# A change to a kernel

A Trainium2 kernel in raw Bass. Each change is traced through the code before it is run; then its result is given, and at the end why.

## The inputs

The reference program's inputs, by name, type and shape:

~~~text
x: float32 [2, 512, 128]
cond_1024: float32 [2, 128]
L0_cond_weight: float32 [128, 128]
L0_attn_w_qkv: float32 [384, 128]
L0_attn_w_out: float32 [128, 128]
L0_cond2_W_router: float32 [8, 256]
L0_cond2_router_bias: float32 [8]
L0_cond2_s_w1: float32 [2, 256, 128]
L0_cond2_s_w3: float32 [2, 256, 128]
L0_cond2_s_w2: float32 [2, 128, 256]
L0_cond2_r_w1: float32 [8, 128, 128]
L0_cond2_r_w2: float32 [8, 128, 128]
L0_ffn_W1: float32 [128, 32]
L0_ffn_b1: float32 [32]
L0_ffn_W2: float32 [32, 8]
L0_ffn_b2: float32 [8]
L0_ffn_Wa: float32 [8, 128, 512]
L0_ffn_Wb: float32 [8, 512, 128]
~~~

## The kernel

This version passes the check below. Parts that the changes do not touch are left out, as marked.

~~~python
import numpy as np
from contextlib import ExitStack
import concourse.bass as bass
from concourse import mybir
ALU = mybir.AluOpType
ACT = mybir.ActivationFunctionType
AX = mybir.AxisListType
F32 = mybir.dt.float32
F32R = mybir.dt.float32r
BF16 = mybir.dt.bfloat16
U32 = mybir.dt.uint32
P = 128
B, S, D = 2, 512, 128
NT = B * S
H, HD = 16, 8
HG = 4
NG = H // HG
GROUPS = B * NG
KB = S // P
VC = 2 * HD
MXU = 12
STU = 6
BIG = -1.0e30
BANK = 512
EXPERTS, SHARED, HID_S, HID_R = 8, 2, 256, 128
ZONES, TOPZ, DFF, RH = 8, 3, 512, 32
MX_UNITS = [(0, (0, 1)), (0, (2, 3)), (1, (0, 1)), (1, (2, 3))] + \
           [(qb, (j,)) for qb in (2, 3) for j in range(HG)]
SH_UNITS = SHARED * HID_S // P
EXP_UNITS = SH_UNITS + EXPERTS
ZM = DFF // P
FFN_UNITS = TOPZ * ZM
E_TOTAL = B * EXP_UNITS
STEPS = B * TOPZ
UNITS = [u for b in range(B) for u in
         [("shared", b, i) for i in range(SH_UNITS)] + [("routed", b, e) for e in range(EXPERTS)]] + \
        [("zone", b, i) for b in range(B) for i in range(FFN_UNITS)]
N_UNITS = len(UNITS)
RING = 3
LO_POOL = range(SH_UNITS, EXP_UNITS + SH_UNITS)
LAG = 3
ZSLOTS = 4
UP_COLS = SHARED * 2 * HID_S + EXPERTS * HID_R
DN_COLS = (SH_UNITS + EXPERTS) * D
C_SEL, C_ID, C_MASK, C_ONE, C_SELE = 0, 512, 640, 768, 1024
C_END = C_SELE + EXPERTS * P
W_OUT, W_R, W_RT, W_RB, W_IOTA, W_Z1, W_Z2, W_B1, W_B2, W_ID = 0, 128, 136, 168, 176, 184, 216, 224, 225, 233
W_END = W_ID + P
def f32_of(ap):
    return ap.bitcast(F32)
def spread(units, others):
    total = sum(c for c, _ in others)
    order, done, k = [], 0.0, 0
    for cost, what in others:
        while k < len(units) and done >= k * total / len(units):
            order.append(units[k])
            k += 1
        order.append(what)
        done += cost
    return order + units[k:]
def program(nc, io, scratch, out):
    ctx = ExitStack()
    with ctx:
        def sb(name, shape, dt=F32):
            return ctx.enter_context(nc.sbuf_tensor("t_" + name, shape, dt))
        def sem(name):
            return ctx.enter_context(nc.semaphore(name))
        psum = ctx.enter_context(nc.psum_tensor("psum", [P, 8, BANK], F32))
        MX, ST, PV, QM = psum[:, 0:2, :], psum[:, 2:6, :], psum[:, 6, :], psum[:, 7, :]
        OUT, MISC = psum[:, 7, :], psum[:, 6, :]
        cond = sb("cond", [P, B])
        ys = sb("ys", [P, B])
        ys_sq = sb("ys_sq", [P, B])
        dvar = sb("dvar", [P, B])
        dexp = sb("dexp", [P, B])
        dinv = sb("dinv", [P, B])
        w_cond_sq = sb("w_cond_sq", [P, D])
        xT = sb("xT", [P, NT])
        small = sb("small", [P, W_END])
        sel = sb("sel", [P, NG, 4, P], F32R)
        ident_r = sb("ident_r", [P, P], F32R)
        ident_b = sb("ident_b", [P, P], BF16)
        mask_b = sb("mask_b", [P, P], BF16)
        qk_hi = sb("qk_hi", [P, 2, S], F32R)
        q_mov = sb("q_mov", [P, 2, S], F32R)
        stacked = sb("stacked", [P, 2 * GROUPS, S], F32R)
        v_all = sb("v_all", [P, (GROUPS * KB * HG + 1) * VC])
        q_pad = [sb(f"q_pad{s}", [P, HG, S], F32R) for s in range(2)]
        k_pad = [sb(f"k_pad{s}", [P, HG, S], F32R) for s in range(2)]
        neg_max = [sb(f"neg_max{s}", [P, KB, HG]) for s in range(2)]
        max_pad = [sb(f"max_pad{s}", [P, KB, HG, 32], BF16) for s in range(2)]
        probs = [sb(f"probs{s}", [P, 3, HG, BANK]) for s in range(2)]
        o_sb = [sb(f"o_sb{s}", [P, S]) for s in range(2)]
        packed_out = sb("packed_out", [P, S])
        packed_sum = sb("packed_sum", [P, S])
        x1 = sb("x1", [P, NT])
        raw = sb("raw", [P, UP_COLS + DN_COLS])
        up_hi = sb("up_hi", [P, UP_COLS], F32R)
        up_lo = sb("up_lo", [P, UP_COLS], F32R)
        dn_hi = sb("dn_hi", [P, DN_COLS], F32R)
        dn_lo = sb("dn_lo", [P, DN_COLS], F32R)
        p0 = probs[0][:].rearrange("p c j k -> p (c j k)")
        p1 = probs[1][:].rearrange("p c j k -> p (c j) k")
        cos_t, sin_t = p0[:, 0:S], p0[:, S:2 * S]
        w_qkv, w_rot = p0[:, 2 * S:2 * S + 3 * D], p0[:, 3 * S:3 * S + 2 * D]
        w_cond = p0[:, 3 * S + 2 * D:3 * S + 3 * D]
        consts = p0[:, 4 * S:4 * S + C_END]
        xs, xc = p1[:, 0:2, :], p1[:, 2:4, :]
        rope_c, rope_s, roped = p1[:, 4:6, :], p1[:, 6:8, :], p1[:, 8:10, :]
        qk_lo = q_mov
        flat = [t[:].rearrange("p c j k -> p (c j) k") for t in probs]
        zone_a, x12, y = flat[0][:, 0:8, :], flat[0][:, 8:10, :], flat[0][:, 10:12, :]
        zone_b, x2 = flat[1][:, 0:8, :], flat[1][:, 8:10, :]
        x1_hi, x1_lo = stacked[:, 0:2, :], stacked[:, 2:4, :]
        x2_hi, x2_lo = stacked[:, 4:6, :], stacked[:, 6:8, :]
        zone_w = [stacked[:, 8:12, :], stacked[:, 12:16, :], k_pad[0][:], k_pad[1][:]]
        h_hi = [q_pad[0][:, r, :] for r in range(RING)]
        h_lo = [q_pad[1][:, r, :] for r in range(RING)]
        gates_t = [q_pad[b][:, RING, :] for b in range(B)]
        sel_e = sel[:].rearrange("p g t m -> p (g t) m")[:, 0:EXPERTS, :]
        act_out = [raw[:, r * S:(r + 1) * S] for r in range(RING)]
        hidden = [raw[:, (RING + r) * S:(RING + r + 1) * S] for r in range(RING)]
        silu = raw[:, 2 * RING * S:(2 * RING + 1) * S]
        temb = sb("temb", [P, B, P])
        shape_g = [P, B, KB, EXPERTS]
        e_neg, e_one, sig, rank = (sb(x, shape_g) for x in ("e_neg", "e_one", "sig", "rank"))
        top = sb("top", [P, B, KB, 8])
        top_i = sb("top_i", [P, B, KB, 8], U32)
        top_f = sb("top_f", [P, B, KB, 2])
        eq0, eq1, chosen, s_sel = (sb(x, shape_g) for x in ("eq0", "eq1", "chosen", "s_sel"))
        denom, okay, denom_e, inv_d, scale_s, scale_c = (
            sb(x, [P, B, KB]) for x in ("denom", "okay", "denom_e", "inv_d", "scale_s", "scale_c"))
        part_s, part_c, gate = (sb(x, shape_g) for x in ("part_s", "part_c", "gate"))
        gate_hl = sb("gate_hl", [P, B, KB, 2 * EXPERTS])
        euler = sb("euler", [P, KB, EXPERTS])
        pooled = sb("pooled", [P, B])
# ... lines 137 to 173 left out
        def cols(b):
            return slice(b * S, (b + 1) * S)
        def up_cols(kind, i):
            if kind == "shared":
                e, m = divmod(i, HID_S // P)
                return [(2 * e + t) * HID_S + m * P for t in range(2)]
            return [SHARED * 2 * HID_S + i * P]
        def dn_col(kind, i):
            return i * D if kind == "shared" else (SH_UNITS + i) * D
        def pair_of(i):
            r = 0 if i < SH_UNITS else i % RING
            return psum[:, 2 * r:2 * r + 2, :]
        def run(extras, i):
            for what in extras.get(i, []):
                what()
        @block.sync
        def _(sp):
            sp.dma_start(cond[:], io["condT"]).then_inc(ld_cond, 16)
            sp.dma_start(w_cond, io["L0_cond_weight"]).then_inc(ld_cond, 16)
            sp.dma_start(xT[:, cols(0)], io["xT"][:, cols(0)]).then_inc(ld_cond, 16)
            sp.dma_start(w_qkv, io["w_qkvT"]).then_inc(ld_proj, 16)
            sp.dma_start(w_rot, io["w_rotT"]).then_inc(ld_proj, 16)
            sp.dma_start(p0[:, 0:2 * S], io["rotary"]).then_inc(ld_rot, 16)
            sp.dma_start(consts, io["consts"]).then_inc(ld_const, 16)
            sp.dma_start(xT[:, cols(1)], io["xT"][:, cols(1)]).then_inc(ld_x1, 16)
            sp.dma_start(raw[:], io["experts"]).then_inc(ld_raw, 16)
            sp.dma_start(small[:], io["small"]).then_inc(ld_small, 16)
            def pad_q(n):
                s = n % 2
                sp.wait_ge(rep_copied, 2 * n + 1)
                if n >= 2:
                    sp.wait_ge(mx_full, (n - 1) * MXU)
                for j in range(HG):
                    q = slice(32 * j, 32 * j + 32)
                    sp.dma_start(f32_of(q_pad[s][q, j, :]), f32_of(stacked[q, 2 * n, :])).then_inc(q_padded[s], 16)
            def pad_k(n):
                s = n % 2
                sp.wait_ge(rep_copied, 2 * n + 2)
                if n >= 2:
                    sp.wait_ge(st_full, (n - 1) * STU)
                for j in range(HG):
                    q = slice(32 * j, 32 * j + 32)
                    sp.dma_start(f32_of(k_pad[s][q, j, :]), f32_of(stacked[q, 2 * n + 1, :])).then_inc(k_padded[s], 16)
            def store_sums(n):
                sp.wait_ge(pv_copied, n + 1)
                sp.dma_start(scratch[n], o_sb[n % 2][:]).then_inc(stored[n % 2], 16)
# ... lines 220 to 226 left out
            for n in range(GROUPS):
# ... lines 228 to 232 left out
                if n % NG == NG - 1:
# ... lines 234 to 240 left out
                    for dst, r0 in ((packed_sum, HD), (packed_out, 0)):
                        sp.dma_start(dst[:], rows[:, r0:r0 + HD, :]).then_inc(packed, 16)
            sp.wait_ge(pv_full, GROUPS)
            for lo in range(0, ZONES, 4):
                sp.dma_start(zone_a[:, lo:lo + 4, :],
                             io["L0_ffn_Wa"][lo:lo + 4].rearrange("e p f -> p e f")).then_inc(ld_zones, 16)
                sp.dma_start(zone_b[:, lo:lo + 4, :].rearrange("p e (m d) -> p e m d", m=ZM),
                             io["L0_ffn_Wb"][lo:lo + 4].rearrange("e (m p) d -> p e m d", p=P)).then_inc(ld_zones, 16)
            for b in range(B):
                sp.wait_ge(y_ready, b + 1)
                sp.dma_start(out[:, cols(b)], y[:, b, :]).then_inc(stored_y, 16)
            sp.wait_ge(stored_y, 16 * B)
        @block.gpsimd
        def _(pool):
            G = nc.gpsimd
            for s in range(2):
                last = G.memset(max_pad[s][:], 0.0)
            last.then_inc(pads_early, 1)
            G.memset(f32_of(sel[:]), 0.0).then_inc(sel_zero, 1)
            G.memset(dexp[:], -0.5).then_inc(sq_ready, 1)
            pool.wait_ge(ld_cond, 48)
            G.tensor_tensor(w_cond_sq[:], w_cond, w_cond, ALU.mult).then_inc(sq_ready, 1)
            pool.wait_ge(sq_ready, 2)
            pool.wait_ge(dvar_ready, 1)
            G.tensor_tensor(dinv[:], dvar[:], dexp[:], ALU.pow).then_inc(dinv_ready, 1)
            G.memset(f32_of(k_pad[0][:]), 0.0)
            G.memset(v_all[:], 1.0).then_inc(v_ones, 1)
            G.memset(f32_of(q_pad[1][:]), 0.0)
            G.memset(f32_of(k_pad[1][:]), 0.0).then_inc(pads_zero, 1)
            G.memset(ones_row[:], 1.0)
            G.memset(euler[:], float(np.e)).then_inc(euler_ready, 1)
            chunks = [(up_hi, up_lo, c, c) for c in range(0, UP_COLS, S)] + \
                     [(dn_hi, dn_lo, c, UP_COLS + c) for c in range(0, DN_COLS, S)]
            def split(k):
                hi, lo, c, at = chunks[k]
                if k == 0:
                    pool.wait_ge(ld_raw, 16)
                G.tensor_copy(hi[:, c:c + S], raw[:, at:at + S]).then_inc(w_hi, 1)
                pool.wait_ge(w_hi, k + 1)
                G.tensor_tensor(lo[:, c:c + S], raw[:, at:at + S], f32_of(hi[:, c:c + S]),
                                ALU.subtract).then_inc(w_lo, 1)
            split(0)
            for i in range(2):
                pool.wait_ge(rope_ready, 4 + 2 * i + 2)
                pool.wait_ge(lo_ready, 2)
                G.tensor_tensor(roped[:, i, :], rope_c[:, i, :], rope_s[:, i, :], ALU.add).then_inc(roped_ready, 1)
            for i in range(2):
                pool.wait_ge(hi_ready, 2 + i + 1)
                pool.wait_ge(rep_ready, 2 * NG)
                G.tensor_tensor(qk_lo[:, i, :], roped[:, i, :], f32_of(qk_hi[:, i, :]),
                                ALU.subtract).then_inc(lo_ready, 1)
            next_split = 1
            pool.wait_ge(rep_ready, 2 * GROUPS)
            G.memset(f32_of(sel_e), 0.0).then_inc(sele_zero, 1)
            for n in range(GROUPS):
                for c in range(3):
                    pool.wait_ge(exp_done, STU * n + 2 * c + 2)
                    for o in ((0,) if c < 2 else (0, 3 * P)):
                        tri = probs[n % 2][:, c, :, o:o + P]
                        last = G.affine_select(out=tri, in_=tri, compare_op=ALU.is_ge, fill=0.0, base=0,
                                               pattern=[[0, HG], [1, P]], channel_multiplier=-1)
                    last.then_inc(masked, 1)
                    if c == 2 and next_split < len(chunks):
                        split(next_split)
                        next_split += 1
                if n == GROUPS - 2:
                    for b in range(B):
                        pool.wait_ge(mx_full, GROUPS * MXU)
                        G.memset(f32_of(gates_t[b]), 0.0).then_inc(gates_zero, 1)
            for i in LO_POOL:
# ... lines 311 to 313 left out
                G.tensor_tensor(h_lo[i % RING], hidden[i % RING], f32_of(h_hi[i % RING]),
                                ALU.subtract).then_inc(lo_done, 1)
            for b in range(B):
                pool.wait_ge(x1_ready, b + 1)
                pool.wait_ge(x2_ready, b + 1)
                G.tensor_tensor(x12[:, b, :], x1[:, cols(b)], x2[:, b, :], ALU.add).then_inc(x12_ready, 1)
                pool.wait_ge(z_diff, b + 1)
                G.tensor_tensor(zexp[:, b, :], euler[0:1, 0, 0:TOPZ], zdiff[:, b, :], ALU.pow).then_inc(z_exp, 1)
                for k in range(TOPZ):
# ... lines 323 to 326 left out
                    G.tensor_tensor(w[:, 1, :], zone_a[:, bass.ds(zone, 1), :], f32_of(w[:, 0, :]),
                                    ALU.subtract).then_inc(a_lo, 1)
                    pool.wait_ge(z_all, b + 1)
                    G.tensor_tensor(w[:, 2, :], zone_b[:, bass.ds(zone, 1), :],
                                    zw_all[:, b, k:k + 1].broadcast_to([P, DFF]), ALU.mult).then_inc(b_hi, 1)
        @block.vector
        def _(dve):
            V = nc.vector
            V.memset(f32_of(q_pad[0][:]), 0.0).then_inc(pad0_zero, 1)
            dve.wait_ge(ld_cond, 48)
            V.tensor_scalar(ys[:], cond[:], float(np.float32(1.0) / np.sqrt(np.float32(D))), None,
                            ALU.mult).then_inc(ys_ready, 1)
            dve.wait_ge(ys_ready, 1)
            V.tensor_scalar(xs[:, 0, :], xT[:, cols(0)], ys[:, 0:1], None, ALU.mult).then_inc(xs_ready, 1)
            V.tensor_tensor(ys_sq[:], ys[:], ys[:], ALU.mult).then_inc(ys_ready, 1)
            dve.wait_ge(dsum_ready, 1)
            V.tensor_scalar(dvar[:], QM[:, 0:B], 1e-8, None, ALU.add).then_inc(dvar_ready, 1)
            dve.wait_ge(dinv_ready, 1)
            def modulate(b):
                dve.wait_ge(cond_ready, b + 1)
                V.tensor_scalar(xc[:, b, :], psum[:, 6 + b, :], dinv[:, b:b + 1], None, ALU.mult).then_inc(xc_ready, 1)
            def rotate(b, i):
                dve.wait_ge(qk_ready, 2 * b + i + 1)
                if b:
                    dve.wait_ge(roped_ready, i + 1)
                V.tensor_tensor(rope_c[:, i, :], ST[:, 2 * i, :], cos_t, ALU.mult).then_inc(rope_ready, 1)
                V.tensor_tensor(rope_s[:, i, :], ST[:, 2 * i + 1, :], sin_t, ALU.mult).then_inc(rope_ready, 1)
            def reduce_max(n, u):
                s = n % 2
                qb, heads = MX_UNITS[u]
                width = P * (qb + 1)
                dve.wait_ge(mx_full, MXU * n + u + 1)
                src = MX[:, u % 2, :]
                if len(heads) == 2:
                    src = src.rearrange("p (h k) -> p h k", h=2)
                    out_ = neg_max[s][:, qb, heads[0]:heads[0] + 2]
                    V.tensor_reduce(out_, src[:, :, 0:width], AX.X, ALU.max, negate=True).then_inc(mx_reduced, 1)
                else:
                    out_ = neg_max[s][:, qb, heads[0]:heads[0] + 1]
                    V.tensor_reduce(out_, src[:, 0:width], AX.X, ALU.max, negate=True).then_inc(mx_reduced, 1)
            def place_max(n):
                s = n % 2
                dve.wait_ge(mx_reduced, MXU * (n + 1))
                if n >= 2:
                    dve.wait_ge(qm_full, n - 1)
                else:
                    dve.wait_ge(pads_early, 1)
                V.tensor_copy(max_pad[s][:, :, :, 0], neg_max[s][:]).then_inc(mhi_ready, 1)
                dve.wait_ge(mhi_ready, n + 1)
                V.tensor_tensor(max_pad[s][:, :, :, 1], neg_max[s][:], max_pad[s][:, :, :, 0],
                                ALU.subtract).then_inc(m_ready, 1)
            modulate(0)
            dve.wait_ge(ld_rot, 16)
            for i in range(2):
                rotate(0, i)
                dve.wait_ge(rope_ready, 2 * i + 2)
                V.tensor_tensor(roped[:, i, :], rope_c[:, i, :], rope_s[:, i, :], ALU.add).then_inc(roped_ready, 1)
                if i == 0:
                    dve.wait_ge(ld_x1, 16)
                    V.tensor_scalar(xs[:, 1, :], xT[:, cols(1)], ys[:, 1:2], None, ALU.mult).then_inc(xs_ready, 1)
                dve.wait_ge(hi_ready, i + 1)
                V.tensor_tensor(qk_lo[:, i, :], roped[:, i, :], f32_of(qk_hi[:, i, :]),
                                ALU.subtract).then_inc(lo_ready, 1)
            modulate(1)
            for n in range(2):
# ... lines 392 to 396 left out
            def normalise(b, part, parts):
                c = slice(part * S // parts, (part + 1) * S // parts)
                dve.wait_ge(packed, 32 * (b + 1))
                done = b * P + (part + 1) * P // parts
                V.reciprocal(packed_sum[:, c], packed_sum[:, c]).then_inc(inv_ready, P // parts)
                if part == parts - 1:
                    dve.wait_ge(inv_ready, done)
                    V.tensor_tensor(packed_out[:], packed_out[:], packed_sum[:], ALU.mult).then_inc(onorm_ready, 1)
            def residual(b):
                dve.wait_ge(proj_ready, b + 1)
                bank = psum[:, 0, :] if b == 0 else MISC
                V.tensor_tensor(x1[:, cols(b)], bank, xT[:, cols(b)], ALU.add).then_inc(x1_ready, 1)
            def x1_low(b):
                dve.wait_ge(x1_hi_ready, b + 1)
                V.tensor_tensor(x1_lo[:, b, :], x1[:, cols(b)], f32_of(x1_hi[:, b, :]),
                                ALU.subtract).then_inc(x1_lo_ready, 1)
            steps = [0]
            def step(ins):
                steps[0] += 1
                ins.then_inc(gate_step, 1)
                dve.wait_ge(gate_step, steps[0])
# ... lines 418 to 457 left out
            def zstep(ins):
                zsteps[0] += 1
                ins.then_inc(z_step, 1)
                dve.wait_ge(z_step, zsteps[0])
            def choose_zones(b):
                dve.wait_ge(z_logit, b + 1)
                zstep(V.tensor_tensor(zl[:, b, :], MISC[0:1, 72:80], small[0:1, W_B2:W_B2 + ZONES], ALU.add))
                zstep(V.max(ztop[:, b, :], zl[:, b, :]))
                V.max_index(zidx[:, b, :], ztop[:, b, :], zl[:, b, :])
                V.tensor_scalar(zdiff[:, b, :], ztop[:, b, 0:TOPZ], ztop[:, b, 0:1], None,
                                ALU.subtract).then_inc(z_diff, 1)
            def weigh_zones(b):
                dve.wait_ge(z_exp, b + 1)
                zstep(V.tensor_reduce(zsum[:, b:b + 1], zexp[:, b, :], AX.X, ALU.add))
                zstep(V.reciprocal(zinv[:, b:b + 1], zsum[:, b:b + 1]))
                V.tensor_scalar(zw[:, b, :], zexp[:, b, :], zinv[:, b:b + 1], None, ALU.mult).then_inc(z_w, 1)
            def spread_weights(b):
                dve.wait_ge(z_bc, b + 1)
                V.tensor_copy(zw_all[:, b, :], MISC[:, 80:80 + TOPZ]).then_inc(z_all, 1)
            def zone_b_low(z):
                b, k = divmod(z, TOPZ)
                w = zone_w[z % ZSLOTS]
                dve.wait_ge(z_diff, b + 1)
                zone = V.value_load(zidx[0:1, b, k:k + 1], min_val=0, max_val=ZONES - 1)
                dve.wait_ge(b_hi, z + 1)
                V.scalar_tensor_tensor(w[:, 3, :], zone_b[:, bass.ds(zone, 1), :], zw_all[:, b, k:k + 1],
                                       f32_of(w[:, 2, :]), ALU.mult, ALU.subtract).then_inc(b_lo, 1)
            n_silu = [0]
            def finish_hidden(i):
# ... lines 487 to 495 left out
                if kind == "shared":
                    if i:
                        dve.wait_ge(h_ready, i)
                    V.scalar_tensor_tensor(silu, act_out[r], 1.0, pair[:, 0, :], ALU.add,
                                           ALU.mult).then_inc(silu_done, 1)
                    n_silu[0] += 1
                    dve.wait_ge(silu_done, n_silu[0])
                    V.tensor_tensor(hidden[r], silu, pair[:, 1, :], ALU.mult).then_inc(h_ready, 1)
                else:
                    V.tensor_tensor(hidden[r], act_out[r], pair[:, 1, :], ALU.mult).then_inc(h_ready, 1)
            def hidden_lo(i):
                r = i % RING
                src_ = act_out[r] if UNITS[i][0] == "zone" else hidden[r]
                if i in LO_POOL:
                    return
                dve.wait_ge(hi_done, i + 1)
                if i == LO_POOL.stop:
                    dve.wait_ge(lo_done, i)
                if i >= RING:
                    dve.wait_ge(down_done, i - RING + 1)
                V.tensor_tensor(h_lo[r], src_, f32_of(h_hi[r]), ALU.subtract).then_inc(lo_done, 1)
            def x2_low(b):
                dve.wait_ge(x2_hi_ready, b + 1)
                V.tensor_tensor(x2_lo[:, b, :], x2[:, b, :], f32_of(x2_hi[:, b, :]),
                                ALU.subtract).then_inc(x2_lo_ready, 1)
            def add_residual(b):
                dve.wait_ge(down_done, E_TOTAL + (b + 1) * FFN_UNITS)
                dve.wait_ge(x12_ready, b + 1)
                V.tensor_tensor(y[:, b, :], OUT, x12[:, b, :], ALU.add).then_inc(y_ready, 1)
            for n in range(2, GROUPS):
                for u in range(MXU):
                    reduce_max(n, u)
                    if n == GROUPS - 1 and u % 3 != 2:
                        normalise(0, u // 3 * 2 + u % 3, 8)
                place_max(n)
            dve.wait_ge(ld_small, 16)
            for b in range(B):
                V.tensor_copy(temb[:, b, :], cond[:, b:b + 1].broadcast_to([P, P])).then_inc(temb_ready, 1)
            residual(0)
            x1_low(0)
            dve.wait_ge(w_lo, len(range(0, UP_COLS, S)) + len(range(0, DN_COLS, S)))
            for part in range(4):
                gates(0, part)
            extras = {i: [(lambda i=i: normalise(1, i - 4, 4))] for i in range(4, 8)}
            extras[8] = [lambda: residual(1)]
            extras[9] = [lambda: x1_low(1)]
            for i, parts in ((12, (0, 1)), (13, (2, 3))):
                extras[i] = [lambda part=part: gates(1, part) for part in parts]
            for b in range(B):
# ... lines 545 to 554 left out
                    hidden_lo(i - 1)
                run(extras, i)
            add_residual(1)
        @block.scalar
        def _(act):
            A = nc.scalar
            act.wait_ge(ld_const, 16)
            act.wait_ge(sel_zero, 1)
            for g in range(NG):
                q = slice(32 * g, 32 * g + 32)
                A.copy(sel[q, g, :, :], consts[q, C_SEL:C_ID].rearrange("p (t m) -> p t m", t=4))
            A.copy(ident_b[:], consts[:, C_ID:C_MASK])
            A.copy(mask_b[:], consts[:, C_MASK:C_ONE]).then_inc(const_ready, 1)
            def take_hi(b, i):
                act.wait_ge(roped_ready, 2 * b + i + 1)
                if b:
                    act.wait_ge(rep_ready, 2 * NG)
                A.copy(qk_hi[:, i, :], roped[:, i, :]).then_inc(hi_ready, 1)
            def copy_v(b):
                act.wait_ge(v_ready, b + 1)
                if b == 0:
                    act.wait_ge(v_ones, 1)
                v_cols = v_all[:, 0:GROUPS * KB * HG * VC].rearrange("p (n k j c) -> p n k j c", n=GROUPS, k=KB, j=HG)
                for kb in range(KB):
                    A.copy(v_cols[:, b * NG:(b + 1) * NG, kb, :, 0:HD],
                           QM[:, kb * P:(kb + 1) * P].rearrange("p (g j d) -> p g j d", g=NG, j=HG)
                           ).then_inc(v_copied, 1)
            def copy_stacked(w):
                i = w % 2
                act.wait_ge(rep_ready, w + 1)
                if i == 0:
                    A.copy(stacked[:, w, :], ST[:, w % 4, :]).then_inc(rep_copied, 1)
                else:
                    A.activation(stacked[:, w, :], ST[:, w % 4, :], ACT.Identity,
                                 bias=consts[:, C_ONE:C_ONE + 1]).then_inc(rep_copied, 1)
            def exp(n, u):
                s = n % 2
                c, h2 = divmod(u, 2)
                act.wait_ge(st_full, STU * n + u + 1)
                if n >= 2 and u == 0:
                    act.wait_ge(pv_full, n - 1)
                w = (BANK, 3 * P, BANK)[c]
                A.activation(probs[s][:, c, 2 * h2:2 * h2 + 2, 0:w],
                             ST[:, 2 * (u % 2):2 * (u % 2) + 2, 0:w], ACT.Exp,
                             scale=float(1.0 / np.sqrt(np.float32(HD)))).then_inc(exp_done, 1)
            def copy_qm(n):
                act.wait_ge(qm_full, n + 1)
                A.copy(q_mov[:, n % 2, :], QM).then_inc(qm_copied, 1)
            def copy_pv(n):
                act.wait_ge(pv_full, n + 1)
                if n >= 2:
                    act.wait_ge(stored[n % 2], 16 * (n // 2))
                A.copy(o_sb[n % 2][:], PV).then_inc(pv_copied, 1)
            def x1_high(b):
                act.wait_ge(x1_ready, b + 1)
                A.copy(x1_hi[:, b, :], x1[:, cols(b)]).then_inc(x1_hi_ready, 1)
            def activate(i):
                kind, b, w = UNITS[i]
# ... lines 613 to 628 left out
            def hidden_hi(i):
                r = i % RING
                if UNITS[i][0] == "zone":
                    src_ = act_out[r]
                    act.wait_ge(act_done, i + 1)
                else:
                    src_ = hidden[r]
                    act.wait_ge(h_ready, i + 1)
                if i >= RING:
                    act.wait_ge(down_done, i - RING + 1)
                    act.wait_ge(lo_done, i - RING + 1)
                A.copy(h_hi[r], src_).then_inc(hi_done, 1)
            def gates_t_copy(b):
                act.wait_ge(gateT_full, b + 1)
                act.wait_ge(gates_zero, B)
                A.copy(gates_t[b][0:2 * EXPERTS, :], psum[0:2 * EXPERTS, 7 - b, :]).then_inc(gateT_copied, 1)
            def finish_experts(b):
                act.wait_ge(down_done, EXP_UNITS * (b + 1))
                A.activation(x2[:, b, :], OUT, ACT.Identity, scale=1.0 / 16.0,
                             accum_out=pooled[:, b:b + 1]).then_inc(x2_ready, 1)
                act.wait_ge(x2_ready, b + 1)
                A.copy(x2_hi[:, b, :], x2[:, b, :]).then_inc(x2_hi_ready, 1)
            def zone_a_high(z):
                b, k = divmod(z, TOPZ)
                act.wait_ge(z_diff, b + 1)
                zone = A.value_load(zidx[0:1, b, k:k + 1], min_val=0, max_val=ZONES - 1)
                if z == 0:
                    act.wait_ge(ld_zones, 16 * 4)
                if z >= ZSLOTS:
                    act.wait_ge(down_done, E_TOTAL + ZM * (z - ZSLOTS + 1))
                A.copy(zone_w[z % ZSLOTS][:, 0, :], zone_a[:, bass.ds(zone, 1), :]).then_inc(a_hi, 1)
            def router_tanh(b):
                act.wait_ge(z_hid, b + 1)
                A.activation(hid[:, b:b + 1], MISC[0:RH, 64:65], ACT.Tanh, scale=1.0 / S,
                             bias=small[0:RH, W_B1:W_B1 + 1]).then_inc(z_tanh, 1)
            def exp_of_minus_logits(b):
                act.wait_ge(logits, b + 1)
                bank = psum[:, 1, 0:KB * EXPERTS] if b == 0 else MISC[:, 0:KB * EXPERTS]
                A.activation(e_neg[:, b], bank.rearrange("p (t e) -> p t e", t=KB), ACT.Exp,
                             scale=-1.0).then_inc(expneg, 1)
# ... lines 669 to 683 left out
            A.copy(sel_e[0:2 * EXPERTS, :, :],
                   consts[0:2 * EXPERTS, C_SELE:C_END].rearrange("p (e m) -> p e m", e=EXPERTS)).then_inc(sele_ready, 1)
            exp(0, 0)
            exp(0, 1)
# ... lines 688 to 729 left out
        @block.tensor
        def _(pe):
            T = nc.tensor
            pe.wait_ge(pads_early, 1)
            warm = max_pad[0][:].rearrange("p a b c -> p (a b c)")
            for _ in range(WARM):
                T.matmul(ST[:, 0, :], warm[:, 0:P], warm, start=True, stop=True)
            pe.wait_ge(ys_ready, 1)
            pe.wait_ge(xs_ready, 1)
            T.matmul(PV, w_cond, xs[:, 0, :], start=True, stop=True).then_inc(cond_ready, 1)
            pe.wait_ge(ys_ready, 2)
            pe.wait_ge(sq_ready, 2)
            T.matmul(QM[:, 0:B], w_cond_sq[:], ys_sq[:], start=True, stop=True).then_inc(dsum_ready, 1)
            def modulate(b):
                pe.wait_ge(xs_ready, b + 1)
                pe.wait_ge(dvar_ready, 1)
                T.matmul(psum[:, 6 + b, :], w_cond, xs[:, b, :], start=True, stop=True).then_inc(cond_ready, 1)
            def project(b, i):
                pe.wait_ge(xc_ready, b + 1)
                if b == 0:
                    pe.wait_ge(ld_proj, 32)
                else:
                    pe.wait_ge(rep_copied, 2 * NG)
                T.matmul(ST[:, 2 * i, :], w_qkv[:, i * D:(i + 1) * D], xc[:, b, :], start=True, stop=True)
                T.matmul(ST[:, 2 * i + 1, :], w_rot[:, i * D:(i + 1) * D], xc[:, b, :],
                         start=True, stop=True).then_inc(qk_ready, 1)
            def project_v(b):
                if b == 0:
                    pe.wait_ge(xc_ready, 2)
                else:
                    pe.wait_ge(v_copied, KB)
                for kb in range(KB):
                    last = T.matmul(QM[:, kb * P:(kb + 1) * P], xc[:, b, kb * P:(kb + 1) * P],
                                    w_qkv[:, 2 * D:3 * D], start=True, stop=True)
                last.then_inc(v_ready, 1)
            def stack(w):
                b, g, i = w // (2 * NG), w // 2 % NG, w % 2
                if w == 0:
                    pe.wait_ge(const_ready, 1)
                if w % (2 * NG) < 2:
                    pe.wait_ge(lo_ready, 2 * b + i + 1)
                if w % (2 * NG) == 2 or w == 2 * NG:
                    pe.wait_ge(rope_ready, 4 * b + 4)
                if w % (2 * NG) >= 4:
                    pe.wait_ge(rep_copied, w - 3)
                T.matmul(ST[:, w % 4, :], sel[:, g, 2 * i, :], qk_hi[:, i, :], start=True, stop=False)
                T.matmul(ST[:, w % 4, :], sel[:, g, 2 * i + 1, :], qk_lo[:, i, :],
                         start=False, stop=True).then_inc(rep_ready, 1)
            def scores_for_max(n, u):
                s = n % 2
                qb, heads = MX_UNITS[u]
                width = max(2 * P, P * (qb + 1))
                if u == 0:
                    pe.wait_ge(q_padded[s], 16 * HG * (n // 2 + 1))
                    pe.wait_ge(rep_copied, 2 * n + 2)
                if n or u > 1:
                    pe.wait_ge(mx_reduced, MXU * n + u - 1)
                for i, j in enumerate(heads):
                    o = MX[:, u % 2, i * 2 * P:i * 2 * P + width]
                    diag = MX[:, u % 2, i * 2 * P + qb * P:i * 2 * P + (qb + 1) * P]
                    T.matmul(o, q_pad[s][:, j, qb * P:(qb + 1) * P], stacked[:, 2 * n + 1, 0:width],
                             start=True, stop=True)
                    last = T.matmul(diag, mask_b[:], ident_b[:], start=False, stop=True, skip_group_check=True)
                last.then_inc(mx_full, 1)
            def lay_max_under_q(n):
                pe.wait_ge(m_ready, n + 1)
                if n == 0:
                    pe.wait_ge(v_copied, B * KB)
                    pe.wait_ge(const_ready, 2)
                else:
                    pe.wait_ge(qm_copied, n)
                T.matmul(QM, ident_r[:], stacked[:, 2 * n, :], start=True, stop=True)
                for qb in range(KB):
                    last = T.matmul(QM[:, qb * P:(qb + 1) * P],
                                    max_pad[n % 2][:, qb, :, :].rearrange("p j r -> p (j r)"), ident_b[:],
                                    start=False, stop=True, skip_group_check=True)
                last.then_inc(qm_full, 1)
            def scores_for_exp(n, u, i):
                s = n % 2
                c, h2 = divmod(u, 2)
                if i == 0:
                    if u == 0:
                        pe.wait_ge(qm_copied, n + 1)
                        pe.wait_ge(k_padded[s], 16 * HG * (n // 2 + 1))
                    if n == 0 and u < 2:
                        pe.wait_ge(rep_copied, 2 * GROUPS)
                    else:
                        pe.wait_ge(exp_done, STU * n + u - 1)
# ... lines 818 to 827 left out
                if i == 1:
                    last.then_inc(st_full, 1)
            def weigh_v(n, kb):
                c = min(kb, 2)
# ... lines 832 to 843 left out
                if kb == 3:
                    last.then_inc(pv_full, 1)
            project(0, 0)
            project(0, 1)
# ... lines 848 to 865 left out
            def project_out(b):
                pe.wait_ge(onorm_ready, b + 1)
                pe.wait_ge(ld_small, 16)
                if b == 0:
                    pe.wait_ge(mx_reduced, GROUPS * MXU)
                T.matmul(psum[:, 0, :] if b == 0 else MISC, small[:, W_OUT:W_OUT + D], packed_out[:],
                         start=True, stop=True).then_inc(proj_ready, 1)
            def route_experts(b):
                pe.wait_ge(temb_ready, B)
                pe.wait_ge(x1_ready, b + 1)
                bank = psum[:, 1, :] if b == 0 else MISC
                T.matmul(bank[:, 0:KB * EXPERTS], temb[:, b, :], small[:, W_RT:W_RB], start=True, stop=True)
                for t in range(KB):
                    last = T.matmul(bank[:, t * EXPERTS:(t + 1) * EXPERTS],
                                    x1[:, b * S + t * P:b * S + (t + 1) * P], small[:, W_R:W_RT],
                                    start=False, stop=True, skip_group_check=True)
                last.then_inc(logits, 1)
            def three(o, hi, lo, x_hi, x_lo, start, stop):
                T.matmul(o, hi, x_hi, start=start, stop=False)
                T.matmul(o, lo, x_hi, start=False, stop=False)
                return T.matmul(o, hi, x_lo, start=False, stop=stop)
            def up(i):
# ... lines 888 to 894 left out
                elif i < SH_UNITS + RING - 1:
                    pe.wait_ge(exp_done, GROUPS * STU)
                else:
                    if UNITS[i - RING][0] != "zone":
# ... lines 899 to 910 left out
                else:
# ... lines 912 to 916 left out
                    if kind == "routed":
# ... lines 918 to 920 left out
                        last = T.matmul(pair_of(i)[:, 1, :], sel_e[:, w, :], gates_t[b], start=True, stop=True)
                last.then_inc(up_full, 1)
            def down(i):
                kind, b, w = UNITS[i]
# ... lines 925 to 942 left out
                        pe.wait_ge(b_lo, z + 1)
                else:
                    c = dn_col(kind, w)
                    hi, lo = dn_hi[:, c:c + D], dn_lo[:, c:c + D]
                three(OUT, hi, lo, h_hi[r], h_lo[r], first, final).then_inc(down_done, 1)
            def transpose_gates(b):
                pe.wait_ge(gate_ready, b + 1)
                if b == 0:
                    pe.wait_ge(qm_copied, GROUPS)
                pe.wait_ge(expneg, b + 1)
                for t in range(KB):
                    last = T.transpose(psum[:, 7 - b, :][0:2 * EXPERTS, t * P:(t + 1) * P], gate_hl[:, b, t, :],
                                       small[:, W_ID:W_ID + P])
                last.then_inc(gateT_full, 1)
            def zone_hidden(b):
                pe.wait_ge(x2_ready, b + 1)
                if b == 0:
                    pe.wait_ge(gateT_copied, B)
                else:
                    pe.wait_ge(z_all, b)
                T.matmul(MISC[0:RH, 64:65], small[:, W_Z1:W_Z1 + RH], pooled[:, b:b + 1],
                         start=True, stop=True).then_inc(z_hid, 1)
            def zone_logits(b):
                pe.wait_ge(z_tanh, b + 1)
                T.matmul(MISC[0:1, 72:80], hid[:, b:b + 1], small[0:RH, W_Z2:W_Z2 + ZONES],
                         start=True, stop=True).then_inc(z_logit, 1)
            def zone_spread(b):
                pe.wait_ge(z_w, b + 1)
                T.matmul(MISC[:, 80:80 + TOPZ], ones_row[:], zw[:, b, :], start=True, stop=True).then_inc(z_bc, 1)
            for n in range(GROUPS):
                def ex(n_, u):
                    cost = (0.21, 0.16, 0.21)[u // 2]
                    return [(cost, lambda i=i: scores_for_exp(n_, u, i)) for i in range(2)] if n_ < GROUPS else []
                def pv(kb):
                    return [((0.9, 0.7, 0.5, 0.25)[kb], lambda: weigh_v(n, kb))]
# ... lines 978 to 1002 left out
WARM = 10
def host_constants():
    pattern = np.zeros((4, 32, P), np.float32)
    for j in range(HG):
        for d in range(HD):
            src = j * HD + d
            for t, blocks in enumerate(((1, 2), (3,), (1, 3), (2,))):
                for r in blocks:
                    pattern[t, src, 32 * j + HD * r + d] = 1.0
    consts = np.zeros((P, C_END), np.float32)
    consts[:, C_SEL:C_ID] = np.tile(pattern.transpose(1, 0, 2).reshape(32, 4 * P), (4, 1))
    consts[:, C_ID:C_MASK] = np.eye(P, dtype=np.float32)
    k, q = np.mgrid[0:P, 0:P]
    consts[:, C_MASK:C_ONE] = np.where(k > q, np.float32(BIG), np.float32(0.0))
    consts[:, C_ONE] = np.isin(np.arange(P) % 32, (0, 1))
    for e in range(EXPERTS):
        consts[[e, EXPERTS + e], C_SELE + e * P:C_SELE + (e + 1) * P] = 1.0
    half = HD // 2
    inv = (1.0 / np.power(np.float32(10000.0), np.arange(half, dtype=np.float32) / np.float32(half))).astype(np.float32)
    ang = (np.arange(S, dtype=np.float32)[:, None] * inv[None, :]).astype(np.float64)
    cos = np.cos(ang).astype(np.float32).T
    sin = np.sin(ang).astype(np.float32).T
    cos = np.tile(np.concatenate([cos, cos]), (H, 1))
    sin = np.tile(np.concatenate([-sin, sin]), (H, 1))
    return consts, np.concatenate([cos, sin], axis=1)
def swapped(w):
    return w.reshape(-1, 2, HD // 2, D)[:, ::-1].reshape(-1, D)
def laid_out(inputs):
    a = {k: np.asarray(v) for k, v in inputs.items()}
    consts, rotary = host_constants()
    wq = a["L0_attn_w_qkv"]
    small = np.zeros((P, W_END), np.float32)
    small[:, W_OUT:W_OUT + D] = a["L0_attn_w_out"].T
    wr = a["L0_cond2_W_router"]
    small[:, W_R:W_R + EXPERTS] = wr[:, 0:D].T
    small[:, W_RT:W_RB] = np.tile(wr[:, D:2 * D].T, (1, KB))
    small[:, W_RB:W_RB + EXPERTS] = a["L0_cond2_router_bias"][None, :]
    small[:, W_IOTA:W_IOTA + EXPERTS] = np.arange(EXPERTS)[None, :]
    small[:, W_Z1:W_Z1 + RH] = a["L0_ffn_W1"]
    small[0:RH, W_Z2:W_Z2 + ZONES] = a["L0_ffn_W2"]
    small[0:RH, W_B1] = a["L0_ffn_b1"]
    small[0, W_B2:W_B2 + ZONES] = a["L0_ffn_b2"]
    small[:, W_ID:W_END] = np.eye(P, dtype=np.float32)
    up = np.stack([a["L0_cond2_s_w1"], a["L0_cond2_s_w3"]], axis=1)
    experts = [up.transpose(3, 0, 1, 2).reshape(D, -1), a["L0_cond2_r_w1"].transpose(2, 0, 1).reshape(D, -1),
               a["L0_cond2_s_w2"].reshape(SHARED, D, HID_S // P, P).transpose(3, 0, 2, 1).reshape(P, -1),
               a["L0_cond2_r_w2"].transpose(2, 0, 1).reshape(HID_R, -1)]
    arrays = {
        "xT": a["x"].reshape(NT, D).T, "condT": a["cond_1024"].T, "L0_cond_weight": a["L0_cond_weight"],
        "w_qkvT": wq.T, "w_rotT": swapped(wq[:2 * D]).T, "rotary": rotary, "consts": consts, "small": small,
        "experts": np.concatenate(experts, axis=1),
        "L0_ffn_Wa": a["L0_ffn_Wa"], "L0_ffn_Wb": a["L0_ffn_Wb"],
    }
    return {k: np.ascontiguousarray(v) for k, v in arrays.items()}
def kernel(**inputs):
    import concourse.bacc as bacc
    from concourse.bass_utils import run_bass_kernel_spmd
    nc = bacc.Bacc("TRN2", target_bir_lowering=False, num_devices=1)
    arrays = laid_out(inputs)
    io = {n: nc.dram_tensor("in_" + n, a.shape, F32, kind="ExternalInput").ap() for n, a in arrays.items()}
    scratch = nc.dram_tensor("scratch", (GROUPS, P, S), F32, kind="Internal").ap()
    out = nc.dram_tensor("out_0_dram", (D, NT), F32, kind="ExternalOutput").ap()
    program(nc, io, scratch, out)
    r = run_bass_kernel_spmd(nc, [{"in_" + n: a for n, a in arrays.items()}], core_ids=[0])
    return np.ascontiguousarray(r.results[0]["out_0_dram"].T).reshape(B, S, D)
~~~

## The check

Each version is built for the chip and then run in the instruction-level simulator with its race detector on. The run must end, and the outputs must be finite and agree with the reference within bounds. A version can fail by a data race, a semaphore race, a deadlock, NaN or inf, wrong values, a read of memory that it has not written, or a refusal by the build. The simulator fills memory that was never written with NaN and refuses most reads of bytes that still belong to an earlier tile.

## Change 1, to the kernel above

~~~diff
--- before.py
+++ after.py
@@ -44,8 +44,8 @@
 DN_COLS = (SH_UNITS + EXPERTS) * D
 C_SEL, C_ID, C_MASK, C_ONE, C_SELE = 0, 512, 640, 768, 1024
 C_END = C_SELE + EXPERTS * P
-W_OUT, W_R, W_RT, W_RB, W_IOTA, W_Z1, W_Z2, W_B1, W_B2, W_ID = 0, 128, 136, 168, 176, 184, 216, 224, 225, 233
-W_END = W_ID + P
+W_OUT, W_R, W_RT, W_RB, W_IOTA, W_Z1, W_Z2, W_B1, W_B2 = 0, 128, 136, 168, 176, 184, 216, 224, 225
+W_END = W_B2 + ZONES
 def f32_of(ap):
     return ap.bitcast(F32)
 def spread(units, others):
@@ -74,20 +74,19 @@
         dvar = sb("dvar", [P, B])
         dexp = sb("dexp", [P, B])
         dinv = sb("dinv", [P, B])
-        w_cond_sq = sb("w_cond_sq", [P, D])
         xT = sb("xT", [P, NT])
         small = sb("small", [P, W_END])
         sel = sb("sel", [P, NG, 4, P], F32R)
         ident_r = sb("ident_r", [P, P], F32R)
         ident_b = sb("ident_b", [P, P], BF16)
-        mask_b = sb("mask_b", [P, P], BF16)
+        causal = sb("causal", [P, S])
         qk_hi = sb("qk_hi", [P, 2, S], F32R)
         q_mov = sb("q_mov", [P, 2, S], F32R)
         stacked = sb("stacked", [P, 2 * GROUPS, S], F32R)
         v_all = sb("v_all", [P, (GROUPS * KB * HG + 1) * VC])
         q_pad = [sb(f"q_pad{s}", [P, HG, S], F32R) for s in range(2)]
         k_pad = [sb(f"k_pad{s}", [P, HG, S], F32R) for s in range(2)]
-        neg_max = [sb(f"neg_max{s}", [P, KB, HG]) for s in range(2)]
+        row_max = [sb(f"row_max{s}", [P, KB, HG]) for s in range(2)]
         max_pad = [sb(f"max_pad{s}", [P, KB, HG, 32], BF16) for s in range(2)]
         probs = [sb(f"probs{s}", [P, 3, HG, BANK]) for s in range(2)]
         o_sb = [sb(f"o_sb{s}", [P, S]) for s in range(2)]
@@ -107,6 +106,7 @@
         consts = p0[:, 4 * S:4 * S + C_END]
         xs, xc = p1[:, 0:2, :], p1[:, 2:4, :]
         rope_c, rope_s, roped = p1[:, 4:6, :], p1[:, 6:8, :], p1[:, 8:10, :]
+        w_cond_sq = p1[:, 10, 0:D]
         qk_lo = q_mov
         flat = [t[:].rearrange("p c j k -> p (c j) k") for t in probs]
         zone_a, x12, y = flat[0][:, 0:8, :], flat[0][:, 8:10, :], flat[0][:, 10:12, :]
@@ -121,7 +121,7 @@
         act_out = [raw[:, r * S:(r + 1) * S] for r in range(RING)]
         hidden = [raw[:, (RING + r) * S:(RING + r + 1) * S] for r in range(RING)]
         silu = raw[:, 2 * RING * S:(2 * RING + 1) * S]
-        temb = sb("temb", [P, B, P])
+        temb = causal[:, 0:B * P].rearrange("p (b t) -> p b t", b=B)
         shape_g = [P, B, KB, EXPERTS]
         e_neg, e_one, sig, rank = (sb(x, shape_g) for x in ("e_neg", "e_one", "sig", "rank"))
         top = sb("top", [P, B, KB, 8])
@@ -253,13 +253,14 @@
         @block.gpsimd
         def _(pool):
             G = nc.gpsimd
+            G.memset(causal[:, 0:S - P], 0.0)
             for s in range(2):
                 last = G.memset(max_pad[s][:], 0.0)
             last.then_inc(pads_early, 1)
             G.memset(f32_of(sel[:]), 0.0).then_inc(sel_zero, 1)
             G.memset(dexp[:], -0.5).then_inc(sq_ready, 1)
             pool.wait_ge(ld_cond, 48)
-            G.tensor_tensor(w_cond_sq[:], w_cond, w_cond, ALU.mult).then_inc(sq_ready, 1)
+            G.tensor_tensor(w_cond_sq, w_cond, w_cond, ALU.mult).then_inc(sq_ready, 1)
             pool.wait_ge(sq_ready, 2)
             pool.wait_ge(dvar_ready, 1)
             G.tensor_tensor(dinv[:], dvar[:], dexp[:], ALU.pow).then_inc(dinv_ready, 1)
@@ -356,14 +357,12 @@
                 qb, heads = MX_UNITS[u]
                 width = P * (qb + 1)
                 dve.wait_ge(mx_full, MXU * n + u + 1)
-                src = MX[:, u % 2, :]
-                if len(heads) == 2:
-                    src = src.rearrange("p (h k) -> p h k", h=2)
-                    out_ = neg_max[s][:, qb, heads[0]:heads[0] + 2]
-                    V.tensor_reduce(out_, src[:, :, 0:width], AX.X, ALU.max, negate=True).then_inc(mx_reduced, 1)
-                else:
-                    out_ = neg_max[s][:, qb, heads[0]:heads[0] + 1]
-                    V.tensor_reduce(out_, src[:, 0:width], AX.X, ALU.max, negate=True).then_inc(mx_reduced, 1)
+                for i, j in enumerate(heads):
+                    scores = MX[:, u % 2, i * 2 * P:i * 2 * P + width]
+                    last = V.tensor_tensor_reduce(scores, scores,
+                                                  causal[:, S - width:S], 1.0, 3 * BIG, ALU.add, ALU.max,
+                                                  row_max[s][:, qb, j:j + 1])
+                last.then_inc(mx_reduced, 1)
             def place_max(n):
                 s = n % 2
                 dve.wait_ge(mx_reduced, MXU * (n + 1))
@@ -371,10 +370,10 @@
                     dve.wait_ge(qm_full, n - 1)
                 else:
                     dve.wait_ge(pads_early, 1)
-                V.tensor_copy(max_pad[s][:, :, :, 0], neg_max[s][:]).then_inc(mhi_ready, 1)
+                V.tensor_scalar(max_pad[s][:, :, :, 0], row_max[s][:], -1.0, None, ALU.mult).then_inc(mhi_ready, 1)
                 dve.wait_ge(mhi_ready, n + 1)
-                V.tensor_tensor(max_pad[s][:, :, :, 1], neg_max[s][:], max_pad[s][:, :, :, 0],
-                                ALU.subtract).then_inc(m_ready, 1)
+                V.scalar_tensor_tensor(max_pad[s][:, :, :, 1], row_max[s][:], -1.0, max_pad[s][:, :, :, 0],
+                                       ALU.mult, ALU.subtract).then_inc(m_ready, 1)
             modulate(0)
             dve.wait_ge(ld_rot, 16)
             for i in range(2):
@@ -529,6 +528,7 @@
                         normalise(0, u // 3 * 2 + u % 3, 8)
                 place_max(n)
             dve.wait_ge(ld_small, 16)
+            dve.wait_ge(mx_reduced, GROUPS * MXU)
             for b in range(B):
                 V.tensor_copy(temb[:, b, :], cond[:, b:b + 1].broadcast_to([P, P])).then_inc(temb_ready, 1)
             residual(0)
@@ -564,7 +564,7 @@
                 q = slice(32 * g, 32 * g + 32)
                 A.copy(sel[q, g, :, :], consts[q, C_SEL:C_ID].rearrange("p (t m) -> p t m", t=4))
             A.copy(ident_b[:], consts[:, C_ID:C_MASK])
-            A.copy(mask_b[:], consts[:, C_MASK:C_ONE]).then_inc(const_ready, 1)
+            A.copy(causal[:, S - P:S], consts[:, C_MASK:C_ONE]).then_inc(const_ready, 1)
             def take_hi(b, i):
                 act.wait_ge(roped_ready, 2 * b + i + 1)
                 if b:
@@ -739,7 +739,7 @@
             T.matmul(PV, w_cond, xs[:, 0, :], start=True, stop=True).then_inc(cond_ready, 1)
             pe.wait_ge(ys_ready, 2)
             pe.wait_ge(sq_ready, 2)
-            T.matmul(QM[:, 0:B], w_cond_sq[:], ys_sq[:], start=True, stop=True).then_inc(dsum_ready, 1)
+            T.matmul(QM[:, 0:B], w_cond_sq, ys_sq[:], start=True, stop=True).then_inc(dsum_ready, 1)
             def modulate(b):
                 pe.wait_ge(xs_ready, b + 1)
                 pe.wait_ge(dvar_ready, 1)
@@ -786,10 +786,8 @@
                     pe.wait_ge(mx_reduced, MXU * n + u - 1)
                 for i, j in enumerate(heads):
                     o = MX[:, u % 2, i * 2 * P:i * 2 * P + width]
-                    diag = MX[:, u % 2, i * 2 * P + qb * P:i * 2 * P + (qb + 1) * P]
-                    T.matmul(o, q_pad[s][:, j, qb * P:(qb + 1) * P], stacked[:, 2 * n + 1, 0:width],
-                             start=True, stop=True)
-                    last = T.matmul(diag, mask_b[:], ident_b[:], start=False, stop=True, skip_group_check=True)
+                    last = T.matmul(o, q_pad[s][:, j, qb * P:(qb + 1) * P], stacked[:, 2 * n + 1, 0:width],
+                                    start=True, stop=True)
                 last.then_inc(mx_full, 1)
             def lay_max_under_q(n):
                 pe.wait_ge(m_ready, n + 1)
@@ -952,7 +950,7 @@
                 pe.wait_ge(expneg, b + 1)
                 for t in range(KB):
                     last = T.transpose(psum[:, 7 - b, :][0:2 * EXPERTS, t * P:(t + 1) * P], gate_hl[:, b, t, :],
-                                       small[:, W_ID:W_ID + P])
+                                       f32_of(ident_r[:]))
                 last.then_inc(gateT_full, 1)
             def zone_hidden(b):
                 pe.wait_ge(x2_ready, b + 1)
@@ -1013,7 +1011,7 @@
     consts[:, C_SEL:C_ID] = np.tile(pattern.transpose(1, 0, 2).reshape(32, 4 * P), (4, 1))
     consts[:, C_ID:C_MASK] = np.eye(P, dtype=np.float32)
     k, q = np.mgrid[0:P, 0:P]
-    consts[:, C_MASK:C_ONE] = np.where(k > q, np.float32(BIG), np.float32(0.0))
+    consts[:, C_MASK:C_ONE] = np.where(k > q, np.float32(BIG), np.float32(0.0)).T
     consts[:, C_ONE] = np.isin(np.arange(P) % 32, (0, 1))
     for e in range(EXPERTS):
         consts[[e, EXPERTS + e], C_SELE + e * P:C_SELE + (e + 1) * P] = 1.0
@@ -1042,7 +1040,6 @@
     small[0:RH, W_Z2:W_Z2 + ZONES] = a["L0_ffn_W2"]
     small[0:RH, W_B1] = a["L0_ffn_b1"]
     small[0, W_B2:W_B2 + ZONES] = a["L0_ffn_b2"]
-    small[:, W_ID:W_END] = np.eye(P, dtype=np.float32)
     up = np.stack([a["L0_cond2_s_w1"], a["L0_cond2_s_w3"]], axis=1)
     experts = [up.transpose(3, 0, 1, 2).reshape(D, -1), a["L0_cond2_r_w1"].transpose(2, 0, 1).reshape(D, -1),
                a["L0_cond2_s_w2"].reshape(SHARED, D, HID_S // P, P).transpose(3, 0, 2, 1).reshape(P, -1),
~~~

### Trace

1. The hunks in order.
 - Layout constants: `W_ID` goes and `W_END = W_B2 + ZONES`, which is 224. In the before code `W_B1, W_B2` are 224, 225, so the value is recounted in step 2.
 - Tensors: `w_cond_sq` and `mask_b` lose their own storage. `causal` [P, 512] fp32 is new. `neg_max` becomes `row_max`.
 - `w_cond_sq` becomes `p1[:, 10, 0:D]`, and `temb` becomes a view of `causal[:, 0:256]`.
 - GpSimd: a memset of `causal[:, 0:384]` comes first, and the square is written to the new view.
 - VectorE: `reduce_max` becomes one `tensor_tensor_reduce` per head, in place in MX banks 0 and 1. `place_max` negates. A wait on `mx_reduced` comes before `temb`.
 - ScalarE: the mask goes to `causal[:, 384:512]`.
 - TensorE: the mask matmul goes, and the transposes use `f32_of(ident_r[:])`.
 - Host: the mask is transposed, and the identity in `small` is dropped.

2. Does the layout still hold? The names pair as W_OUT 0, W_R 128, W_RT 136, W_RB 168, W_IOTA 176, W_Z1 184, W_Z2 216, W_B1 224, W_B2 225. So `W_B2` is 225, and the 224 of step 1 was wrong: `W_END` is 225 + 8 = 233, exactly the old `W_ID`. The device tensor and the host array both take `W_END`, and `small[0, W_B2:W_B2 + ZONES]` ends at 233. Space per partition: 2048 bytes are added; 512 + 512 + 256 + 1024 are removed. The total shrinks by 256 bytes.

3. Who writes `causal` before its first read? Columns 0 to 383 come from `G.memset(causal[:, 0:S - P], 0.0)`, which carries no increment. The next increment on that queue is `last.then_inc(pads_early, 1)`, after two more memsets. The Trainium skill describes the GpSimd queue as strict FIFO per core, with completion needing all eight cores; each core serves its own partitions in order, so completion of the last memset on every core follows the first memset's share. TensorE begins with `pe.wait_ge(pads_early, 1)`.
 Columns 384 to 511 come from `A.copy(causal[:, S - P:S], ...)`, which itself raises `const_ready` to 1. TensorE waits for that in `stack(0)`.
 VectorE names neither semaphore before `reduce_max(0, 0)`, but it waits `mx_full >= 1`. The score matmul raising it first waits `rep_copied >= 2`, fed by `stack(0)` and `stack(1)`, so it follows both waits. The two writers touch disjoint columns, so neither order between them matters. The chain reaches the read.

4. Does the mask have the right orientation? Before, `mask_b` was stationary, so the matmul added its transpose: output row q, column k got BIG for k > q. Now the host array is transposed: entry [row i, column j] is BIG for j > i, with row the query partition and column the key. That matches.
 Slices: qb = 0 has width 128 and reads `causal[:, 384:512]`, the triangle only. qb = 1 has width 256 and reads 128 zeros then the triangle. qb = 3 has width 512 and reads 384 zeros then the triangle. The triangle lands on columns qb*128 to qb*128 + 127 each time.

5. Are the operands of the new reduction legal and correct? `scores` is fp32 in PSUM and `causal` fp32 in SBUF, so there is one PSUM tensor input, within the rule that at most one may come from PSUM. The output is 4-byte and in place over identical addresses. A two-source instruction gets no two-port mode, so the warned half-and-half overlap order does not arise. The starts of both operands are partition 0.
 Values: scores times 1.0 plus mask, max-reduced from a start of -3e30, which fp32 holds. The diagonal element is always unmasked, so the maximum is the true score maximum. The argument order, scale, initial value, two operations and accumulator, fits the use; the printed code does not define the builder call, and the verdict does not rest on a guess against it.

6. Is MX safe now that VectorE writes it? Unit u = 0 of n = 0: matmuls fill bank 0, `mx_full` becomes 1, and VectorE writes columns 0:128 and 256:384, then the second instruction gives `mx_reduced` = 1. Unit u = 2 waits `mx_reduced >= 1` before refilling bank 0. Unit 7 of n = 1 waits 12 + 6 = 18, which is units 0 to 5 of n = 1; unit 5 last used bank 1. The last, n = 7, u = 11, waits 94, covering unit 9. The first head's instruction has no increment, but VectorE is strict FIFO and the second's completion carries it.
 After the loop, `project_out(0)` waits `GROUPS * MXU` = 96 before bank 0. `route_experts(0)` takes bank 1 after `x1_ready`, which VectorE raises after all its reductions. Each refill matmul has `start=True`, so VectorE's written values are overwritten rather than accumulated on. Removing the mask matmul removes no wait; `last` is now the score matmul, and it still carries `mx_full`.

7. Does `place_max` compute the same numbers? It waits `mx_reduced >= MXU * (n + 1)`, so all `row_max[s]` entries have landed; 4 units times 2 heads plus 8 single heads fill the 16 entries. High part: bf16 of -max. After `mhi_ready`, low part: (max * -1) minus high. The pair sums to -max as before. The next writer of `row_max[s]` is group n + 2 on the same FIFO queue, many instructions later.

8. Is `temb` over `causal` safe? The 256 columns hold zeros that qb = 2 and 3 read. The final reading is unit 11 of n = 7, and `dve.wait_ge(mx_reduced, GROUPS * MXU)` is 96, the full count. Only then are both halves written, and TensorE waits `temb_ready >= B`. No later printed line writes or reads `causal`. Closed by that wait.

9. Is `p1[:, 10, 0:D]` free? `xs`, `xc`, `rope_c`, `rope_s`, `roped` fill rows 0 to 9. Row 10 is c = 2, j = 2 of `probs[1]`. GpSimd writes it, `sq_ready` reaches 2, TensorE waits `sq_ready >= 2` and reads it for `dsum_ready`. The next writer is `exp(1, 5)`, which waits `st_full`, raised by a TensorE matmul far behind in program order; TensorE matmuls complete in order. It then writes all 512 columns of row 10, so no squares remain for `weigh_v`. `zone_b` and `x2` stop at row 9.

10. Does `ident_r` serve the transposes? Its writing line is left out, but `lay_max_under_q(0)` already waits `const_ready >= 2` and multiplies by it as an identity. Zeros and ones survive the F32R rounding exactly. `gate_hl` is fp32 and the bitcast operand is fp32, so the dtypes match; the [128, 128] shape is that of the old slice. TensorE's earlier wait and `qm_copied >= GROUPS` put the transposes well after the write.

11. Weighing: no certain or possible fault was found. The riskiest new access is VectorE's read of `causal` in `reduce_max(0, 0)`, without a direct wait on either writer; `dve.wait_ge(mx_full, MXU * n + u + 1)` closes it through TensorE's waits on `pads_early` and `const_ready`. What is left is the unseen builder form of the reduction. The forecast is that the version passes.

Verdict before the run: it passes the check (chance of passing: 80 in 100).

### Result

The version passed the check.

## Why change 1 passed

A near version failed with a data race:

~~~text
RaceCondition: Single-core race (core 0)
WRITE(t_masked_scores) without proper synchronization with prior op WRITE(t_masked_scores) which is DVE instruction #17, but this WRITE is only synchronized with DVE instructions through #15.
[cut]
~~~

From that version to this one:

~~~diff
--- before.py
+++ after.py
@@ -81,5 +81,4 @@
         ident_b = sb("ident_b", [P, P], BF16)
         causal = sb("causal", [P, S])
-        masked_scores = sb("masked_scores", [P, S])
         qk_hi = sb("qk_hi", [P, 2, S], F32R)
         q_mov = sb("q_mov", [P, 2, S], F32R)
@@ -360,5 +359,6 @@
                 dve.wait_ge(mx_full, MXU * n + u + 1)
                 for i, j in enumerate(heads):
-                    last = V.tensor_tensor_reduce(masked_scores[:, 0:width], MX[:, u % 2, i * 2 * P:i * 2 * P + width],
+                    scores = MX[:, u % 2, i * 2 * P:i * 2 * P + width]
+                    last = V.tensor_tensor_reduce(scores, scores,
                                                   causal[:, S - width:S], 1.0, 3 * BIG, ALU.add, ALU.max,
                                                   row_max[s][:, qb, j:j + 1])
~~~

The riskiest place is where `tensor_tensor_reduce` must put its elementwise result, which nothing uses. The near version sent it to `masked_scores[:, 0:width]`, starting at column 0 for every head and every unit. The loop over `heads` has no wait between its two instructions, and only `last` increments `mx_reduced`. The message reports a write of `t_masked_scores` synchronized with DVE only through #15 while the prior write is #17. That is likely heads 0 and 1 of unit 0, since the message names no second id.

This version writes `scores` back over itself: `MX[:, u % 2, i * 2 * P:i * 2 * P + width]`. For two-head units the columns are disjoint: 0:128 and 256:384 at qb = 0, 0:256 and 256:512 at qb = 1. A bank is reused two units later, when TensorE has waited `MXU * n + u - 1` on `mx_reduced`, and VectorE's wait on `mx_full` carries that order.

The rule comes from the message: a second VectorE write of the same bytes needs synchronization even though both run on one engine. The Trainium skill's ScalarE and VectorE queues are strict FIFO, so the message asks for more. The scratch was never read, so harm on a chip is unlikely; not run.

The trace in hindsight. The forecast was right. Step 6 decided it: it places the two heads in "columns 0:128 and 256:384" and follows `mx_reduced` to `mx_full` for bank reuse. It did not ask why the discarded output needs separate bytes, and step 11 named the `causal` read as riskiest instead. Step 1 is false: `W_END` "is 224"; it is 225 + 8 = 233, as step 2 corrected. Step 7 closed `row_max` reuse on "the same FIFO queue", which the message shows is not enough for this checker between two writes; here the earlier access is a read, which the message does not cover, and the call order that would order it is left out for the first two groups. Step 10 rested on the left-out writer of `ident_r`. The pass settles, in the simulator, step 5's doubt over the form of the reduction and step 10's identity.

To carry over. When a fused reduction must also write an elementwise result that nobody reads, check whether successive instructions on the engine write the same bytes with no semaphore wait between them; this checker reports that write after write despite queue order.
